# Five-layer graph network with edge sums, attention and max over nodes

A Trainium2 kernel in raw Bass, and a series of changes to it. Each change is traced through the code, then its result is given.

The kernel alternates `node_phase` layers with edge phases, after a prologue that derives indices and clears rows of `seeds` in HBM. A node layer runs 14 steps of seven 128-row blocks through `stepped`: SyncE loads and stores, GpSimd gathers and scatters rows, VectorE computes statistics and adds biases, ScalarE takes roots, scales rows into `xh` and copies transposes, and TensorE transposes `xh` and multiplies by `w` into `mm_ps`. Edge phases run 98 groups of 2048 edges, each as four quads, through `pipelined`. Many SBUF buffers have two halves chosen by the parity `h`, and inside a phase every hand-over between engines is a counted semaphore such as `xh_made`, `tr_made`, `mm_made` or `mm_used`. In a node layer the semaphores of the stepped loads, gathers, scatters and stores are split by half, so each wait on them asks for the full count of the DMAs issued on that half.

## The inputs

The reference program's inputs, by name, type and shape:

~~~text
x: float32 [12500, 128]
src: int32 [200000]
dst: int32 [200000]
edge_type_4: int32 [200000]
edge_weight: float32 [200000]
edge_weight1: float32 [200000, 1]
L0_gnn_W: float32 [128, 128]
L0_gnn_b: float32 [128]
L1_gnn_W_res: float32 [128, 128]
L1_gnn_W_msg: float32 [257, 128]
L1_gnn_b_msg: float32 [128]
L1_gnn_W_upd: float32 [256, 128]
L1_gnn_b_upd: float32 [128]
L2_gnn_Wq: float32 [128, 128]
L2_gnn_bq: float32 [128]
L2_gnn_Wk: float32 [128, 128]
L2_gnn_bk: float32 [128]
L2_gnn_Wv: float32 [128, 128]
L2_gnn_bv: float32 [128]
L2_gnn_Wr: float32 [128, 128]
L2_gnn_br: float32 [128]
L3_gnn_weight: float32 [5, 128, 128]
L3_gnn_bias: float32 [5, 128]
~~~

## The kernel

This version passes the check below. Parts that the changes do not touch are left out, as marked.

~~~python
from contextlib import ExitStack
import concourse.bass as bass
import numpy as np
from concourse import mybir
F32, BF16, I32, U32 = mybir.dt.float32, mybir.dt.bfloat16, mybir.dt.int32, mybir.dt.uint32
ALU, ACT, AX = mybir.AluOpType, mybir.ActivationFunctionType, mybir.AxisListType
P = 128
D = 128
N, E = 12500, 200000
QUAD = 4
QE = QUAD * P
TILES = 16
QUADS = TILES // QUAD
GE = TILES * P
GROUPS = -(-E // GE)
EP = GROUPS * GE
NT = EP // P
NB = -(-N // P)
NP = NB * P
STEP = 7
STEPS = NB // STEP
FB, FSTEP = 100, 10
HEADS, HC = 4, 32
RELS = 4
CHUNKS = -(-NT // P)
ACCS = 4
TW = D + HEADS
FAR = 3.0e38
EPS = 1e-5
def made(n):
    return n + 1
def free(n):
    return n - 1
def landed(k, dmas):
    return 16 * dmas * (k + 1)
def landed_before(k, dmas):
    return 16 * dmas * k
def any_yet(count):
    return not isinstance(count, int) or count > 0
# ... lines 40 to 68 left out
def stepped(eng, stages):
    last = STEPS // 2 - 1
    ahead = (1 + max(lead for _, lead in stages)) // 2
    def step(i, s):
        for stage, lead in stages:
            shift, h = divmod(s + lead, 2)
            k = i + shift
            if isinstance(k, int) and not 0 <= k <= last:
                continue
            stage(2 * k + h, h, k)
    for s in range(-max(lead for _, lead in stages), 2):
        step(0, s)
    with eng.Fori(1, last + 1 - ahead) as i:
        step(i, 0)
        step(i, 1)
    for s in range(2 * ahead):
        step(last + 1 - ahead, s)
# ... lines 86 to 102 left out
def at_group(stage):
    return lambda n, h, k, j: stage(n, h, k) if j == 0 else None
# ... lines 105 to 107 left out
class Memory:
# ... lines 109 to 111 left out
    def sb(self, name, shape, dt=F32):
        return self.ctx.enter_context(self.nc.sbuf_tensor(f"{self.phase}_{name}", shape, dt))
    def ps(self, name, shape):
        return self.ctx.enter_context(self.nc.psum_tensor(f"{self.phase}_{name}_psum", shape, F32))
    def sem(self, name):
        self.sems.append(self.nc.alloc_semaphore(name=f"{self.phase}_{name}"))
        return self.sems[-1]
# ... lines 119 to 124 left out
def edge_row(v, after, row, edge, part, part2):
# ... lines 126 to 129 left out
    after(v.tensor_tensor(row, part, part2, ALU.bitwise_or))
def by_step(flat, n):
    return flat.rearrange("(b p) f -> p b f", p=P)[:, bass.ds(n * STEP, STEP), :]
def row_to_all(row, n):
    return row[0:1, bass.ds(n * GE, GE)].broadcast_to([P, GE])
def prologue(nc, a, t, keep):
    with ExitStack() as ctx:
# ... lines 137 to 148 left out
        hist_ps, within_ps, total_ps = m.ps("hist", [P, FB]), m.ps("smaller", [P, FB]), m.ps("total", [P, FB])
        nid = m.sb("nid", [P, FB])
        spare = m.sb("spare", [P, NB])
        before, tile_of, within, rs = (m.sb(x, [P, FB]) for x in ("before", "tileof", "within", "rs"))
        tile_ix = m.sb("tileix", [P, FB], U32)
        stage = m.sb("stage", [P, 2, FSTEP], U32)
        rows = m.sb("rows", [P, 2, FSTEP, P], I32)
        junk2 = m.sb("junk2", [P, P])
        rs_next = m.sb("rsnext", [P, NB])
        edge, part, part2 = (m.sb(x, [P, NB], I32) for x in ("edge", "part", "part2"))
        zero = m.sb("zero", [P, TILES * D])
        consts_in, edges_in, more_in = m.sem("consts_in"), m.sem("edges_in"), m.sem("more_in")
        dve, zeroed, stored, rs_out, rs_in = m.sem("dve"), [m.sem("zeroed0"), m.sem("zeroed1")], m.sem("stored"), m.sem("rs_out"), m.sem("rs_in")
        within_made = m.sem("within_made")
        hot_made, hist_made, hist_copied, smaller_made = m.sem("hot_made"), m.sem("hist_made"), m.sem("hist_copied"), m.sem("smaller_made")
        zero_made, staged, counted = m.sem("zero_made"), m.sem("staged"), m.sem("counted")
        rows_in = [m.sem("rows_in0"), m.sem("rows_in1")]
        rows_ready = m.sem("rows_ready")
        block = ctx.enter_context(nc.Block())
        ROWS_READY = 3
        seeds = t["seeds"]
        @block.sync
        def _(sp):
            for to, of in ((nid, a["nid"]), (spare, a["spare"]), (keep.ident, a["ident"]), (keep.iota, a["iota"]), (keep.eps, a["eps"]), (first, a["first_pt"]), (place_row, a["place_row"]), (upper, a["upper"]), (keep.first_ix, a["dst_first"].rearrange("(g t) -> g t", t=TILES).bitcast(U32))):
                sp.dma_start(to[:, :], of).then_inc(consts_in, 16)
# ... lines 174 to 180 left out
            sp.wait_ge(rows_ready, ROWS_READY)
            sp.dma_start(t["same"].rearrange("o (g e) -> (o g) e", e=GE), same[:, :]).then_inc(stored, 16)
            sp.dma_start(t["far"].rearrange("o (g e) -> (o g) e", e=GE), far[:, :]).then_inc(stored, 16)
            sp.dma_start(t["seed"].rearrange("o (g e) -> (o g) e", e=GE), seed[:, :]).then_inc(stored, 16)
            sp.dma_start(t["digits"].rearrange("d (g e) -> g d e", e=GE), digits[:, :, :]).then_inc(stored, 16)
            sp.wait_ge(counted, 1)
            with nc.allow_non_contiguous_dma("a node's number per partition"):
                sp.dma_start(t["rs"][0:FB * P].rearrange("(b p) -> p b", p=P), rs[:, :]).then_inc(rs_out, 16)
                sp.wait_ge(rs_out, 16)
                sp.dma_start(rs_next[:, :], t["rs"][1:1 + NP].rearrange("(b p) -> p b", p=P)).then_inc(rs_in, 16)
            sp.wait_ge(stored, 16 * 4)
        @block.scalar
        def _(act):
            act.wait_ge(zero_made, 1)
            def clear(g, h, k):
                if any_yet(k):
                    act.wait_ge(zeroed[h], 16 * k)
                act.dma_start(seeds[bass.ds(g * GE, GE), :].rearrange("(p t) f -> p (t f)", p=P), zero[:, :]).then_inc(zeroed[h], 16)
            for g in range(2):
                clear(g, g, 0)
            with act.Fori(1, GROUPS // 2) as i:
                for h in range(2):
                    clear(2 * i + h, h, i)
            for h in range(2):
                act.wait_ge(zeroed[h], 16 * (GROUPS // 2))
        @block.tensor
        def _(pe):
            pe.wait_ge(hot_made, 1)
            for c in range(CHUNKS):
                mm = pe.matmul(hist_ps[:, :], low_hot[:, c, :], high_hot[:, c, :], start=c == 0, stop=c == CHUNKS - 1)
            mm.then_inc(hist_made, 1)
            pe.wait_ge(hist_copied, 1)
            pe.matmul(within_ps[:, :], upper[:, :], hist[:, :], start=True, stop=True)
            pe.matmul(total_ps[:, :], ones[:, :], hist[:, :], start=True, stop=True).then_inc(smaller_made, 1)
        @block.gpsimd
        def _(pool):
            def gather(n, h, k):
                pool_wait(pool, staged, made(n))
                for c in range(FSTEP):
                    pool.indirect_dma_start(out=rows[:, h, c, :], out_offset=None, in_=a["dst_tiles"][:, :], in_offset=bass.IndirectOffsetOnAxis(ap=stage[:, h, c:c + 1], axis=0)).then_inc(rows_in[h], 16)
            skewed(pool, FB // FSTEP, gather, lambda n, h, k: None)
        @block.vector
        def _(v):
            steps = 0
            def after(ins):
                nonlocal steps
                ins.then_inc(dve, 1)
                steps += 1
                v.wait_ge(dve, steps)
            v.memset(zero[:, :], 0.0).then_inc(zero_made, 1)
            after(v.memset(ones[:, :], 1.0))
            v.wait_ge(consts_in, 16 * 9)
# ... lines 233 to 251 left out
            after(v.tensor_tensor(same[:, :], cur[:, :], prev[:, :], ALU.is_equal))
            v.tensor_scalar(far[:, :], same[:, :], -1.0, FAR, ALU.add, ALU.mult).then_inc(rows_ready, 1)
            after(v.tensor_scalar(starts[:, :], same[:, :], -1.0, 1.0, ALU.mult, ALU.add))
            after(v.tensor_tensor(starts[:, :], starts[:, :], place[:, :], ALU.mult))
            v.tensor_tensor_scan(seed[:, :], inside[:, :], starts[:, :], 0.0, ALU.mult, ALU.max).then_inc(rows_ready, 1)
            v.wait_ge(more_in, 16 * 3)
            after(v.tensor_scalar(digit[:, :], src[:, :], 7, None, ALU.logical_shift_right))
# ... lines 259 to 262 left out
            def to_stage(n, h, k):
                if isinstance(n, int) and n < 2:
                    return
                v.wait_ge(rows_in[h], landed_before(k, FSTEP))
                v.tensor_copy(stage[:, h, :], tile_ix[:, bass.ds(n * FSTEP, FSTEP)]).then_inc(staged, 1)
            def count(n, h, k):
                v.wait_ge(rows_in[h], landed(k, FSTEP))
# ... lines 270 to 273 left out
            skewed(v, FB // FSTEP, to_stage, count)
            v.scalar_tensor_tensor(rs[:, :], tile_of[:, :], float(P), within[:, :], ALU.mult, ALU.add).then_inc(counted, 1)
            v.wait_ge(rs_in, 16)
            v.wait_ge(counted, 1)
            after(v.tensor_tensor(keep.has[:, :], rs_next[:, :], rs[:, 0:NB], ALU.is_gt))
# ... lines 279 to 286 left out
def seed_tiles(nc, t, keep, phase):
    with ExitStack() as ctx:
# ... lines 289 to 294 left out
        def _(pool):
            for c in range(TILES):
                pool.indirect_dma_start(out=rows[:, c, :], out_offset=None, in_=t["nodes"][:, :], in_offset=bass.IndirectOffsetOnAxis(ap=keep.first_ix[:, c:c + 1], axis=0)).then_inc(gathered, 16)
        @block.sync
        def _(sp):
            sp.wait_ge(gathered, 16 * TILES)
            sp.dma_start(firsts, rows[:, :, :]).then_inc(stored, 16)
            sp.wait_ge(stored, 16)
def node_phase(nc, a, t, keep, layer, out):
    ins = [["x"], ["x", "acc0", "acc1", "acc2", "acc3"], ["own", "upd"], ["own"], ["own"]][layer]
# ... lines 305 to 315 left out
        ins = [f"own{layer - 1}" if x == "own" else x for x in ins]
    outs = [(f"own{layer}" if x == "own" else x, c, w) for x, c, w in outs]
    with ExitStack() as ctx:
        m = Memory(nc, ctx, f"node{layer}")
        xin = [m.sb(f"in_{x}", [P, 2, STEP, D]) for x in ins]
        xh = m.sb("xh", [P, 2, STEP, D])
        last_ix, seed_ix = m.sb("last_ix", [P, 2, STEP], U32), m.sb("seed_ix", [P, 2, STEP], U32)
        if got:
            res = m.sb("res", [P, 2, STEP, got])
            resT = m.sb("resT", [P, STEP * P])
        if norm:
            stats, mv = m.sb("stats", [P, STEP, 6]), m.sb("mv", [P, STEP, 2])
            dev, inv, shift = m.sb("dev", [P, STEP]), m.sb("inv", [P, STEP]), m.sb("shift", [P, STEP])
        if layer == 2:
            wupd = m.sb("wupd", [P, D])
            upd_ps = [m.ps(f"upd{i}", [P, 1024]) for i in range(2)]
        if layer == 0:
            zero, zero_made, zeroed = m.sb("zero", [P, STEP * D]), m.sem("zero_made"), m.sem("zeroed")
        if layer == 3:
            den = m.sb("den", [P, STEP, HEADS])
        if cat:
            w, bias = m.sb("w", [P, cat]), m.sb("bias", [P, cat])
            xT = m.sb("xT", [P, 2, STEP * P])
            res_out = m.sb("out", [P, 2, STEP, cat])
            turns = 3 if layer < 2 else 1
            mm_ps = [m.ps(f"mm{i}", [P, 1024 if cat > 512 else 512]) for i in range(2 * turns)]
            def slot_of(h, b):
                return mm_ps[(h * STEP + b) % 2] if turns == 1 else mm_ps[turns * h + b % turns]
            def last_use(n, b):
                if turns == 1:
                    return STEP * n + b - 1
                return STEP * n + b - turns + 1 if b >= turns else STEP * (n - 1)
        tr_ps = m.ps("tr", [P, 1024])
        shift_made = m.sem("shift_made")
        weights_in, own_added = m.sem("weights_in"), m.sem("own_added")
        in_landed = [m.sem("in_landed0"), m.sem("in_landed1")]
        res_landed = [m.sem("res_landed0"), m.sem("res_landed1")]
        out_landed = [m.sem("out_landed0"), m.sem("out_landed1")]
        seeds_landed = [m.sem("seeds_landed0"), m.sem("seeds_landed1")]
        last_ix_made, seed_ix_made = m.sem("last_ix_made"), m.sem("seed_ix_made")
        xh_made, tr_made, xT_made = (m.sem(x) for x in ("xh_made", "tr_made", "xT_made"))
        mm_made, mm_used, dev_made, mv_made, dve = (m.sem(x) for x in ("mm_made", "mm_used", "dev_made", "mv_made", "dve"))
        pre_made, preT_made, upd_made, res_masked = (m.sem(x) for x in ("pre_made", "preT_made", "upd_made", "res_masked"))
        block = ctx.enter_context(nc.Block())
        n_out = len(outs) if outs else 1
        n_weights = (2 if cat else 0) + (layer == 2)
        @block.sync
        def _(sp):
            if cat:
                sp.dma_start(w[:, :], a[f"w{layer}"]).then_inc(weights_in, 16)
                sp.dma_start(bias[:, :], a[f"b{layer}"].rearrange("(o c) -> o c", o=1).broadcast_to([P, cat])).then_inc(weights_in, 16)
            if layer == 2:
                sp.dma_start(wupd[:, :], a["w_upd"]).then_inc(weights_in, 16)
            def load(n, h, k):
                if any_yet(free(n)):
                    sp.wait_ge(xh_made, free(n))
                for x, to in zip(ins, xin):
                    sp.dma_start(to[:, h, :, :], by_step(t[x], n)).then_inc(in_landed[h], 16)
            def store(n, h, k):
                if cat:
                    sp.wait_ge(mm_used, STEP * (n + 1))
                    for x, c, wd in outs:
                        sp.dma_start(by_step(t[x], n), res_out[:, h, :, c:c + wd]).then_inc(out_landed[h], 16)
                else:
                    sp.wait_ge(xh_made, made(n))
                    sp.dma_start(by_step(out, n), xh[:, h, :, :]).then_inc(out_landed[h], 16)
            stepped(sp, [(load, 3), (store, 0)])
            for h in range(2):
                sp.wait_ge(out_landed[h], landed(STEPS // 2 - 1, n_out))
        @block.gpsimd
        def _(pool):
            table = {2: "sum1", 3: "sum2", 4: "max3"}.get(layer)
            def gather(n, h, k):
                pool_wait(pool, last_ix_made, made(n))
                if any_yet(free(n)):
                    pool_wait(pool, pre_made if layer == 2 else xh_made, free(n))
                for b in range(STEP):
                    pool.indirect_dma_start(out=res[:, h, b, :], out_offset=None, in_=t[table][:, :], in_offset=bass.IndirectOffsetOnAxis(ap=last_ix[:, h, b:b + 1], axis=0)).then_inc(res_landed[h], 16)
            def scatter(n, h, k):
                pool_wait(pool, seed_ix_made, made(n))
                pool_wait(pool, mm_used, STEP * (n + 1))
                for b in range(STEP):
                    pool.indirect_dma_start(out=t["seeds"][:, :], out_offset=bass.IndirectOffsetOnAxis(ap=seed_ix[:, h, b:b + 1], axis=0), in_=res_out[:, h, b, seeded:seeded + D], in_offset=None).then_inc(seeds_landed[h], 16)
            if got or seeded is not None:
                stepped(pool, ([(gather, 3)] if got else []) + ([(scatter, 0)] if seeded is not None else []))
            if seeded is not None:
                for h in range(2):
                    pool_wait(pool, seeds_landed[h], landed(STEPS // 2 - 1, STEP))
        @block.tensor
        def _(pe):
            if n_weights:
                pe.wait_ge(weights_in, 16 * n_weights)
            if own is not None:
                pe.wait_ge(own_added, 1)
            def update(n, h, k):
                pe.wait_ge(res_masked, made(n))
                if any_yet(free(n)):
                    pe.wait_ge(xT_made, free(n))
                for b in range(STEP):
                    mm = pe.transpose(tr_ps[:, b * P:(b + 1) * P], res[:, h, b, :], keep.ident[:, :])
                mm.then_inc(pre_made, 1)
                pe.wait_ge(preT_made, made(n))
                if any_yet(free(n)):
                    pe.wait_ge(xh_made, free(n))
                for b in range(STEP):
                    mm = pe.matmul(upd_ps[h][:, b * P:(b + 1) * P], resT[:, b * P:(b + 1) * P], wupd[:, :], start=True, stop=True)
                mm.then_inc(upd_made, 1)
            def turn(n, h, k):
                pe.wait_ge(xh_made, made(n))
                if any_yet(made(n - 1)):
                    pe.wait_ge(xT_made, made(n - 1))
                for b in range(STEP):
                    mm = pe.transpose(tr_ps[:, b * P:(b + 1) * P], xh[:, h, b, :], keep.ident[:, :])
                mm.then_inc(tr_made, 1)
            def multiply(n, h, k):
                pe.wait_ge(xT_made, made(n))
                for b in range(STEP):
                    if any_yet(last_use(n, b)):
                        pe.wait_ge(mm_used, last_use(n, b))
                    slot = slot_of(h, b)
                    rows = xT[:, h, b * P:(b + 1) * P]
                    for c in range(0, cat, 512):
                        mm = pe.matmul(slot[:, c:min(cat, c + 512)], rows, w[:, c:min(cat, c + 512)], start=True, stop=True)
                    mm.then_inc(mm_made, 1)
            if cat:
                stepped(pe, [(multiply, 0)] + ([(update, 2)] if layer == 2 else []) + [(turn, 1)])
        @block.scalar
        def _(act):
            def last_indices(n, h, k):
                if any_yet(landed_before(k, STEP)):
                    act.wait_ge(res_landed[h], landed_before(k, STEP))
                act.copy(last_ix[:, h, :], keep.last_ix[:, bass.ds(n * STEP, STEP)]).then_inc(last_ix_made, 1)
            def seed_indices(n, h, k):
                if any_yet(landed_before(k, STEP)):
                    act.wait_ge(seeds_landed[h], landed_before(k, STEP))
                act.copy(seed_ix[:, h, :], keep.seed_ix[:, bass.ds(n * STEP, STEP)]).then_inc(seed_ix_made, 1)
            def copy_sums(n, h, k):
                act.wait_ge(pre_made, made(n))
                if any_yet(made(n - 1)):
                    act.wait_ge(upd_made, made(n - 1))
                act.copy(resT[:, :], tr_ps[:, 0:STEP * P]).then_inc(preT_made, 1)
            def root_and_copy(n, h, k):
                if norm:
                    act.wait_ge(mv_made, made(n))
                    act.activation(dev[:, :], mv[:, :, 1], ACT.Sqrt, bias=keep.eps[:, :]).then_inc(dev_made, 1)
                    act.wait_ge(shift_made, made(n))
                    if cat:
                        if any_yet(free(n)):
                            act.wait_ge(tr_made, free(n))
                    else:
                        if any_yet(landed_before(k, n_out)):
                            act.wait_ge(out_landed[h], landed_before(k, n_out))
                    for b in range(STEP):
                        rows = act.activation(xh[:, h, b, :], xin[0][:, h, b, :], ACT.Identity, scale=inv[:, b:b + 1], bias=shift[:, b:b + 1])
                    rows.then_inc(xh_made, 1)
                if cat:
                    act.wait_ge(tr_made, made(n))
                    if any_yet(STEP * free(n)):
                        act.wait_ge(mm_made, STEP * free(n))
                    act.copy(xT[:, h, :], tr_ps[:, 0:STEP * P]).then_inc(xT_made, 1)
            def clear_sums(n, h, k):
                for acc in range(ACCS):
                    act.dma_start(by_step(t[f"acc{acc}"][0:NP, :], n), zero[:, :].rearrange("p (b f) -> p b f", f=D)).then_inc(zeroed, 16)
            if layer == 0:
                act.wait_ge(zero_made, 1)
                for acc in range(ACCS):
                    act.dma_start(t[f"acc{acc}"][NP:NP + P, :], zero[:, 0:D]).then_inc(zeroed, 16)
            stepped(act, ([(last_indices, 3)] if got else []) + ([(copy_sums, 2)] if layer == 2 else []) + [(root_and_copy, 1)]
                    + ([(seed_indices, 0)] if seeded is not None else []) + ([(clear_sums, 0)] if layer == 0 else []))
            if layer == 0:
                act.wait_ge(zeroed, 16 * ACCS * (STEPS + 1))
        @block.vector
        def _(v):
            if layer == 0:
                v.memset(zero[:, :], 0.0).then_inc(zero_made, 1)
            if cat:
                v.wait_ge(weights_in, 16 * n_weights)
            if own is not None:
                v.tensor_tensor(w[:, own:own + D], w[:, own:own + D], keep.ident[:, :], ALU.add).then_inc(own_added, 1)
            chain = {0: 0, 1: 6, 2: 4, 3: 7, 4: 4}[layer]
            done = 0
            def after(ins, n):
                nonlocal done
                ins.then_inc(dve, 1)
                done += 1
                v.wait_ge(dve, chain * n + done)
            def mask(n, h, k):
                v.wait_ge(res_landed[h], landed(k, STEP))
                return v.tensor_tensor(res[:, h, :, :], res[:, h, :, :], has_of(n).broadcast_to([P, STEP, D]), ALU.mult)
            def mask_sums(n, h, k):
                mask(n, h, k).then_inc(res_masked, 1)
            def has_of(n):
                return keep.has[:, bass.ds(n * STEP, STEP)].unsqueeze(2)
            def normalise(n, h, k):
# ... lines 510 to 513 left out
                if layer == 0:
                    if any_yet(free(n)):
                        v.wait_ge(tr_made, free(n))
                    v.tensor_copy(xh[:, h, :, :], y).then_inc(xh_made, 1)
                    return
                if layer == 1:
# ... lines 520 to 535 left out
                    after(mask(n, h, k), n)
                    after(v.tensor_tensor(y, y, res[:, h, :, :], ALU.add), n)
                for b in range(STEP):
                    st = v.bn_stats(stats[:, b, :], y[:, b, :])
                after(st, n)
                if any_yet(made(n - 1)):
                    v.wait_ge(dev_made, made(n - 1))
                v.nop(nofuse=True)
                for b in range(STEP):
                    ag = v.bn_aggr(mv[:, b, :], stats[:, b, :])
                ag.then_inc(mv_made, 1)
                v.wait_ge(dev_made, made(n))
                if any_yet(made(n - 1)):
                    v.wait_ge(xh_made, made(n - 1))
                after(v.reciprocal(inv[:, :], dev[:, :]), n)
                v.scalar_tensor_tensor(shift[:, :], mv[:, :, 0], -1.0, inv[:, :], ALU.mult, ALU.mult).then_inc(shift_made, 1)
                assert done == chain, (layer, done)
            def add_bias(n, h, k):
                if any_yet(landed_before(k, n_out)):
                    v.wait_ge(out_landed[h], landed_before(k, n_out))
                if seeded is not None:
                    if any_yet(landed_before(k, STEP)):
                        v.wait_ge(seeds_landed[h], landed_before(k, STEP))
                for b in range(STEP):
                    v.wait_ge(mm_made, STEP * n + b + 1)
                    v.tensor_tensor(res_out[:, h, b, :], slot_of(h, b)[:, 0:cat], bias[:, :], ALU.add).then_inc(mm_used, 1)
            if layer == 2:
                stepped(v, [(add_bias, 0), (mask_sums, 2), (normalise, 1)])
            else:
                stepped(v, [(normalise, 1)] + ([(add_bias, 0)] if cat else []))
def edges_sum0(nc, a, t, keep):
    with ExitStack() as ctx:
        m = Memory(nc, ctx, "edge0")
        seeds, seed = m.sb("seeds", [P, 2, TILES, D]), m.sb("seed", [P, 2, GE], BF16)
        spread = m.sb("spread", [P, 2, GE])
        digits, w = m.sb("digits", [2, 2, GE], BF16), m.sb("w", [P, 2, TILES])
        srcf, dup, flag, ix = m.sb("srcf", [P, 2, TILES]), m.sb("dup", [P, 2, TILES]), m.sb("flag", [P, TILES]), m.sb("ix", [P, 2, TILES], U32)
        away = m.sb("away", [P, TILES])
# ... lines 574 to 585 left out
        PER_ACC = TILES // ACCS
        EDGE_DMAS = 3 + QUADS
        IX_STEPS = 3
        @block.sync
        def _(sp):
            for to, of in ((lower, a["lower"]), (trash, a["trash"]), (place_value_in, a["place_value"])):
                sp.dma_start(to[:, :], of).then_inc(consts_in, 16)
            def load(n, h, k):
                if any_yet(QUADS * free(n)):
                    sp.wait_ge(weighted_made, QUADS * free(n))
                sp.dma_start(seed[:, h, :], row_to_all(t["seed"], n)).then_inc(edges_in[h], 16)
                sp.dma_start(digits[:, h, :], t["digits"][:, bass.ds(n * GE, GE)]).then_inc(edges_in[h], 16)
                sp.dma_start(w[:, h, :], a["w_pt"][:, bass.ds(n * TILES, TILES)]).then_inc(edges_in[h], 16)
            def load_seeds(n, h, k, j):
                if any_yet(QUADS * (n - 2) + j + 1):
                    sp.wait_ge(row_made, QUADS * (n - 2) + j + 1)
                sp.dma_start(seeds[:, h, j * QUAD:(j + 1) * QUAD, :].rearrange("p t f -> p (t f)"), by_group(t["seeds"][0:EP, :], n)[:, j * QUAD * D:(j + 1) * QUAD * D]).then_inc(edges_in[h], 16)
            pipelined(sp, [(load_seeds, 0), (at_group(load), 0)])
        @block.gpsimd
        def _(pool):
            def add(n, h, k, j):
                if j == 0:
                    pool_wait(pool, ix_made, made(n))
                pool_wait(pool, sums_made, QUADS * n + j + 1)
                for c in range(QUAD):
                    e = j * QUAD + c
                    if any_yet(16 * (PER_ACC * n + e // ACCS)):
                        pool_wait(pool, added[e % ACCS], 16 * (PER_ACC * n + e // ACCS))
                    pool.indirect_dma_start(out=t[f"acc{e % ACCS}"][:, :], out_offset=bass.IndirectOffsetOnAxis(ap=ix[:, h, e:e + 1], axis=0), in_=sums[:, h, e, :], in_offset=None, compute_op=ALU.add).then_inc(added[e % ACCS], 16)
            pipelined(pool, [(add, 0)])
            for k in range(ACCS):
                pool_wait(pool, added[k], 16 * PER_ACC * GROUPS)
        @block.tensor
        def _(pe):
            pe.wait_ge(place_value_made, 1)
            def spread_quad(n, h, k, j):
# ... lines 622 to 625 left out
                if any_yet(free(q)):
                    pe.wait_ge(equal_made, free(q))
                pe.matmul(src_ps[j % 2][:, :], place_value[:, :], digits[:, h, j * QE:(j + 1) * QE], start=True, stop=True).then_inc(src_made, 1)
                if any_yet(free(q)):
                    pe.wait_ge(weighted_made, free(q))
# ... lines 631 to 645 left out
        def _(act):
            def weigh(n, h, k, j):
                q = QUADS * n + j
                if j == 0:
                    act.wait_ge(edges_in[h], landed(k, EDGE_DMAS))
                act.wait_ge(row_made, made(q))
                if any_yet(free(q)):
                    act.wait_ge(sum_made, free(q))
                for c in range(QUAD):
                    e = j * QUAD + c
                    ins = act.activation(weighted[:, j % 2, c, :], row_ps[j % 2][:, c * D:(c + 1) * D], ACT.Copy, scale=w[:, h, e:e + 1])
                ins.then_inc(weighted_made, 1)
            def copy_sums(n, h, k, j):
                act.wait_ge(sum_made, made(QUADS * n + j))
                if j == 0 and any_yet(free(n)):
                    for s in added:
                        act.wait_ge(s, 16 * PER_ACC * free(n))
                act.copy(sums[:, h, j * QUAD:(j + 1) * QUAD, :], sum_ps[j % 2][:, :].rearrange("p (c f) -> p c f", f=D)).then_inc(sums_made, 1)
            pipelined(act, [(weigh, 0), (copy_sums, 1)])
        @block.vector
        def _(v):
            v.wait_ge(consts_in, 16 * 3)
            v.tensor_copy(place_value[:, :], place_value_in[:, :]).then_inc(place_value_made, 1)
            def spread_group(n, h, k):
# ... lines 670 to 672 left out
                v.tensor_copy(srcf[:, h, :], keep.src_ix[:, bass.ds(n * TILES, TILES)])
                v.tensor_scalar(spread[:, h, :], seed[:, h, :], keep.iota[:, 0:1], None, ALU.is_equal).then_inc(spread_made, 1)
            def compare(n, h, k, j):
                q = QUADS * n + j
# ... lines 677 to 680 left out
                own = srcf[:, h, j * QUAD:(j + 1) * QUAD].unsqueeze(2).broadcast_to([P, QUAD, P])
                v.tensor_tensor(equal[:, j % 2, :, :], src_ps[j % 2][:, :].rearrange("p (c f) -> p c f", f=P), own, ALU.is_equal).then_inc(equal_made, 1)
            def count(n, h, k, j):
                q = QUADS * n + j
                v.wait_ge(equal_made, made(q))
                if any_yet(q):
                    v.wait_ge(dup_made, q)
                v.tensor_tensor(masked[:, :, :], equal[:, j % 2, :, :], lower[:, :].unsqueeze(1).broadcast_to([P, QUAD, P]), ALU.mult).then_inc(masked_made, 1)
                v.wait_ge(masked_made, made(q))
                v.tensor_reduce(dup[:, h, j * QUAD:(j + 1) * QUAD], masked[:, :, :], AX.X, ALU.add).then_inc(dup_made, 1)
            def indices(n, h, k):
                v.wait_ge(dup_made, QUADS * n + QUADS)
                if any_yet(n):
                    v.wait_ge(ix_made, n)
                v.tensor_scalar(away[:, :], srcf[:, h, :], -1.0, trash[:, 0:1], ALU.mult, ALU.add).then_inc(ix_step, 1)
                v.tensor_scalar(flag[:, :], dup[:, h, :], 0.0, None, ALU.is_gt).then_inc(ix_step, 1)
                v.wait_ge(ix_step, IX_STEPS * n + 2)
                v.tensor_tensor(flag[:, :], flag[:, :], away[:, :], ALU.mult).then_inc(ix_step, 1)
                v.wait_ge(ix_step, IX_STEPS * n + 3)
                for s in added:
                    if any_yet(16 * PER_ACC * free(n)):
                        v.wait_ge(s, 16 * PER_ACC * free(n))
                v.tensor_tensor(ix[:, h, :], flag[:, :], srcf[:, h, :], ALU.add).then_inc(ix_made, 1)
            pipelined(v, [(at_group(spread_group), -2), (compare, 0), (count, 0), (at_group(indices), 3)])
class Gathered:
# ... lines 706 to 713 left out
    def gather(self, pool, table, rows_read):
        def gather_quad(n, h, k, j):
# ... lines 716 to 719 left out
            for e in range(j * QUAD, (j + 1) * QUAD):
                pool.indirect_dma_start(out=self.rows[:, h, e, :], out_offset=None, in_=table[:, :], in_offset=bass.IndirectOffsetOnAxis(ap=self.ix[:, h, e:e + 1], axis=0)).then_inc(self.rows_in[h][j], 16)
        pipelined(pool, [(gather_quad, 0)])
    def first_indices(self, act, all_ix):
        for n in range(2):
            act.copy(self.ix[:, n, :], all_ix[:, n * TILES:(n + 1) * TILES]).then_inc(self.ix_made, 1)
    def next_indices(self, act, all_ix, n, h, k, j):
        if j == QUADS - 1 and (not isinstance(n, int) or n + 2 < GROUPS):
            for s in self.rows_in[h]:
                act.wait_ge(s, landed(k, QUAD))
            act.copy(self.ix[:, h, :], all_ix[:, bass.ds(n * TILES + 2 * TILES, TILES)]).then_inc(self.ix_made, 1)
def edges_sum1(nc, a, t, keep):
    with ExitStack() as ctx:
# ... lines 733 to 743 left out
        def _(sp):
            sp.dma_start(w_dist[:, :], a["w_dist"]).then_inc(consts_in, 16)
            def load(n, h, k):
                if any_yet(QUADS * free(n)):
                    sp.wait_ge(run_made, QUADS * free(n))
                sp.dma_start(seed[:, h, :], row_to_all(t["seed"], n)).then_inc(g.edges_in[h], 16)
                sp.dma_start(seeds[:, h, :, :].rearrange("p t f -> p (t f)"), by_group(t["seeds"][0:EP, :], n)).then_inc(g.edges_in[h], 16)
                sp.dma_start(same[:, h, :], row_to_all(t["same"], n)).then_inc(g.edges_in[h], 16)
                sp.dma_start(dist[:, h, :], a["ed_row"][:, bass.ds(n * GE, GE)]).then_inc(g.edges_in[h], 16)
            def store(n, h, k):
                sp.wait_ge(out_made, QUADS * made(n))
                sp.dma_start(by_group(t["sum1"], n), g.out[:, h, :, :].rearrange("p t f -> p (t f)")).then_inc(g.stored[h], 16)
            two_ahead(sp, GROUPS, load, store)
            for h in range(2):
                sp.wait_ge(g.stored[h], landed(GROUPS // 2 - 1, 1))
        @block.gpsimd
        def _(pool):
            g.gather(pool, t["a1"], pre_made)
# ... lines 762 to 790 left out
        def _(act):
            def relu(n, h, k, j):
                q = QUADS * n + j
                act.wait_ge(pre_made, made(q))
                if any_yet(free(q)):
                    act.wait_ge(run_made, free(q))
                act.activation(msg[:, j % 2, :], msg_ps[j % 2][:, :], ACT.Relu).then_inc(msg_made, 1)
                g.next_indices(act, keep.src_ix, n, h, k, j)
            def copy_out(n, h, k, j):
                if j == 0 and any_yet(landed_before(k, 1)):
                    act.wait_ge(g.stored[h], landed_before(k, 1))
                act.wait_ge(turned, made(QUADS * n + j))
                act.copy(g.out[:, h, j * QUAD:(j + 1) * QUAD, :], turn_ps[j % 2][:, :].rearrange("p (c f) -> p c f", f=D)).then_inc(out_made, 1)
            g.first_indices(act, keep.src_ix)
            pipelined(act, [(relu, 0), (copy_out, 1)])
        @block.vector
        def _(v):
            v.memset(run[:, 1, QE - 1:QE], 0.0).then_inc(zeroed, 1)
            v.wait_ge(zeroed, 1)
            def spread_group(n, h, k):
                v.wait_ge(g.edges_in[h], landed(k, g.edge_dmas))
                if any_yet(QUADS * free(n)):
                    v.wait_ge(pre_made, QUADS * free(n))
                v.tensor_scalar(spread[:, h, :], seed[:, h, :], keep.iota[:, 0:1], None, ALU.is_equal).then_inc(spread_made, 1)
            def scan(n, h, k, j):
                q = QUADS * n + j
                v.wait_ge(msg_made, made(q))
                if any_yet(free(q)):
                    v.wait_ge(turned, free(q))
                if any_yet(q):
                    v.wait_ge(run_made, q)
                v.tensor_tensor_scan(run[:, j % 2, :], same[:, h, j * QE:(j + 1) * QE], msg[:, j % 2, :], run[:, (j - 1) % 2, QE - 1:QE], ALU.mult, ALU.add).then_inc(run_made, 1)
            pipelined(v, [(at_group(spread_group), -1), (scan, 0)])
# ... lines 824 to 832 left out
        def _(sp):
            def load(n, h, k):
                if any_yet(QUADS * free(n)):
                    sp.wait_ge(run_made, QUADS * free(n))
                sp.nop(nofuse=True)
                sp.dma_start(far[:, h, :], row_to_all(t["far"], n)).then_inc(g.edges_in[h], 16)
            def store(n, h, k):
                sp.wait_ge(out_made, QUADS * made(n))
                sp.dma_start(by_group(t["max3"], n), g.out[:, h, :, :].rearrange("p t f -> p (t f)")).then_inc(g.stored[h], 16)
            two_ahead(sp, GROUPS, load, store)
            for h in range(2):
                sp.wait_ge(g.stored[h], landed(GROUPS // 2 - 1, 1))
        @block.gpsimd
        def _(pool):
            g.gather(pool, t["rel"], turned_in)
        @block.tensor
        def _(pe):
            def turn_in(n, h, k, j):
                q = QUADS * n + j
                pe.wait_ge(g.rows_in[h][j], landed(k, QUAD))
                if any_yet(free(q)):
                    pe.wait_ge(run_made, free(q))
                for c in range(QUAD):
                    mm = pe.transpose(in_ps[j % 2][:, c * P:(c + 1) * P], g.rows[:, h, j * QUAD + c, :], keep.ident[:, :])
                mm.then_inc(turned_in, 1)
            def turn_out(n, h, k, j):
                q = QUADS * n + j
                pe.wait_ge(run_made, made(q))
                if any_yet(free(q)):
                    pe.wait_ge(out_made, free(q))
                for c in range(QUAD):
                    mm = pe.transpose(turn_ps[j % 2][:, c * P:(c + 1) * P], run[:, j % 2, c * P:(c + 1) * P], keep.ident[:, :])
                mm.then_inc(turned, 1)
            pipelined(pe, [(turn_in, 0), (turn_out, 1)])
        @block.scalar
        def _(act):
            def copy_out(n, h, k, j):
                if j == 0 and any_yet(landed_before(k, 1)):
                    act.wait_ge(g.stored[h], landed_before(k, 1))
                act.wait_ge(turned, made(QUADS * n + j))
                act.copy(g.out[:, h, j * QUAD:(j + 1) * QUAD, :], turn_ps[j % 2][:, :].rearrange("p (c f) -> p c f", f=D)).then_inc(out_made, 1)
                g.next_indices(act, keep.rel_ix, n, h, k, j)
            g.first_indices(act, keep.rel_ix)
            pipelined(act, [(copy_out, 0)])
        @block.vector
        def _(v):
            v.memset(run[:, 1, QE - 1:QE], 0.0).then_inc(zeroed, 1)
            v.wait_ge(zeroed, 1)
            def scan(n, h, k, j):
                q = QUADS * n + j
                if j == 0:
                    v.wait_ge(g.edges_in[h], landed(k, 1))
                v.wait_ge(turned_in, made(q))
                if any_yet(free(q)):
                    v.wait_ge(turned, free(q))
                if any_yet(q):
                    v.wait_ge(run_made, q)
                v.tensor_tensor_scan(run[:, j % 2, :], far[:, h, j * QE:(j + 1) * QE], in_ps[j % 2][:, :], run[:, (j - 1) % 2, QE - 1:QE], ALU.add, ALU.max).then_inc(run_made, 1)
            pipelined(v, [(scan, 0)])
# ... lines 892 to 911 left out
        def _(sp):
            sp.dma_start(heads[:, :], a["heads"]).then_inc(consts_in, 16)
            sp.dma_start(negident[:, :], a["negident"]).then_inc(consts_in, 16)
            def load(n, h, k):
                if any_yet(QUADS * free(n)):
                    sp.wait_ge(fall_made, QUADS * free(n))
                sp.dma_start(seed[:, h, :], row_to_all(t["seed"], n)).then_inc(g.edges_in[h], 16)
                sp.dma_start(seeds[:, h, :, :].rearrange("p t f -> p (t f)"), by_group(t["seeds"][0:EP, :], n)).then_inc(g.edges_in[h], 16)
                sp.dma_start(far[:, h, :], row_to_all(t["far"], n)).then_inc(g.edges_in[h], 16)
            def store(n, h, k):
                sp.wait_ge(num_out, QUADS * made(n))
                sp.wait_ge(den_out, QUADS * made(n))
                sp.dma_start(by_group(t["sum2"], n), g.out[:, h, :, :].rearrange("p t f -> p (t f)")).then_inc(g.stored[h], 16)
            two_ahead(sp, GROUPS, load, store)
            for h in range(2):
                sp.wait_ge(g.stored[h], landed(GROUPS // 2 - 1, 1))
        @block.gpsimd
        def _(pool):
            g.gather(pool, t["kv"], v_turned)
# ... lines 931 to 1076 left out
def build(nc, a, out):
    ctx = ExitStack()
    with ctx:
        def dram(name, shape, dt=F32):
            return nc.dram_tensor(name, shape, dt, kind="Internal").ap()
# ... lines 1082 to 1162 left out
def kernel(**inputs):
# ... lines 1164 to 1167 left out
    a = {k[3:]: nc.dram_tensor(k, v.shape, mybir.dt.from_np(v.dtype), kind="ExternalInput").ap() for k, v in arrays.items()}
    out = nc.dram_tensor("out", (NP, D), F32, kind="ExternalOutput").ap()
# ... lines 1170 to 1173 left out
~~~

## The check

Each version is built for the chip and then run in the instruction-level simulator with its race detector on. The run must end, and the outputs must be finite and agree with the reference within bounds. A version can fail by a data race (a PSUM bank conflict among them), a semaphore race, a deadlock, NaN or inf, wrong values, a read of memory that it has not written, or a refusal by the build. The simulator fills memory that was never written with NaN and refuses most reads of bytes that still belong to an earlier tile.

## Change 1, to the kernel above

~~~diff
--- before.py
+++ after.py
@@ -325,7 +325,7 @@
             resT = m.sb("resT", [P, STEP * P])
         if norm:
             stats, mv = m.sb("stats", [P, STEP, 6]), m.sb("mv", [P, STEP, 2])
-            dev, inv, shift = m.sb("dev", [P, STEP]), m.sb("inv", [P, STEP]), m.sb("shift", [P, STEP])
+            dev, inv = m.sb("dev", [P, STEP]), m.sb("inv", [P, STEP])
         if layer == 2:
             wupd = m.sb("wupd", [P, D])
             upd_ps = [m.ps(f"upd{i}", [P, 1024]) for i in range(2)]
@@ -337,16 +337,8 @@
             w, bias = m.sb("w", [P, cat]), m.sb("bias", [P, cat])
             xT = m.sb("xT", [P, 2, STEP * P])
             res_out = m.sb("out", [P, 2, STEP, cat])
-            turns = 3 if layer < 2 else 1
-            mm_ps = [m.ps(f"mm{i}", [P, 1024 if cat > 512 else 512]) for i in range(2 * turns)]
-            def slot_of(h, b):
-                return mm_ps[(h * STEP + b) % 2] if turns == 1 else mm_ps[turns * h + b % turns]
-            def last_use(n, b):
-                if turns == 1:
-                    return STEP * n + b - 1
-                return STEP * n + b - turns + 1 if b >= turns else STEP * (n - 1)
+            mm_ps = [m.ps(f"mm{i}", [P, 1024 if cat > 512 else 512]) for i in range(2)]
         tr_ps = m.ps("tr", [P, 1024])
-        shift_made = m.sem("shift_made")
         weights_in, own_added = m.sem("weights_in"), m.sem("own_added")
         in_landed = [m.sem("in_landed0"), m.sem("in_landed1")]
         res_landed = [m.sem("res_landed0"), m.sem("res_landed1")]
@@ -430,9 +422,9 @@
             def multiply(n, h, k):
                 pe.wait_ge(xT_made, made(n))
                 for b in range(STEP):
-                    if any_yet(last_use(n, b)):
-                        pe.wait_ge(mm_used, last_use(n, b))
-                    slot = slot_of(h, b)
+                    if any_yet(STEP * n + b - 1):
+                        pe.wait_ge(mm_used, STEP * n + b - 1)
+                    slot = mm_ps[(h * STEP + b) % 2]
                     rows = xT[:, h, b * P:(b + 1) * P]
                     for c in range(0, cat, 512):
                         mm = pe.matmul(slot[:, c:min(cat, c + 512)], rows, w[:, c:min(cat, c + 512)], start=True, stop=True)
@@ -458,16 +450,6 @@
                 if norm:
                     act.wait_ge(mv_made, made(n))
                     act.activation(dev[:, :], mv[:, :, 1], ACT.Sqrt, bias=keep.eps[:, :]).then_inc(dev_made, 1)
-                    act.wait_ge(shift_made, made(n))
-                    if cat:
-                        if any_yet(free(n)):
-                            act.wait_ge(tr_made, free(n))
-                    else:
-                        if any_yet(landed_before(k, n_out)):
-                            act.wait_ge(out_landed[h], landed_before(k, n_out))
-                    for b in range(STEP):
-                        rows = act.activation(xh[:, h, b, :], xin[0][:, h, b, :], ACT.Identity, scale=inv[:, b:b + 1], bias=shift[:, b:b + 1])
-                    rows.then_inc(xh_made, 1)
                 if cat:
                     act.wait_ge(tr_made, made(n))
                     if any_yet(STEP * free(n)):
@@ -545,10 +527,16 @@
                     ag = v.bn_aggr(mv[:, b, :], stats[:, b, :])
                 ag.then_inc(mv_made, 1)
                 v.wait_ge(dev_made, made(n))
-                if any_yet(made(n - 1)):
-                    v.wait_ge(xh_made, made(n - 1))
                 after(v.reciprocal(inv[:, :], dev[:, :]), n)
-                v.scalar_tensor_tensor(shift[:, :], mv[:, :, 0], -1.0, inv[:, :], ALU.mult, ALU.mult).then_inc(shift_made, 1)
+                if cat:
+                    if any_yet(free(n)):
+                        v.wait_ge(tr_made, free(n))
+                else:
+                    if any_yet(landed_before(k, n_out)):
+                        v.wait_ge(out_landed[h], landed_before(k, n_out))
+                for b in range(STEP):
+                    last = v.tensor_scalar(xh[:, h, b, :], y[:, b, :], mv[:, b, 0:1], inv[:, b:b + 1], ALU.subtract, ALU.mult)
+                last.then_inc(xh_made, 1)
                 assert done == chain, (layer, done)
             def add_bias(n, h, k):
                 if any_yet(landed_before(k, n_out)):
@@ -558,7 +546,7 @@
                         v.wait_ge(seeds_landed[h], landed_before(k, STEP))
                 for b in range(STEP):
                     v.wait_ge(mm_made, STEP * n + b + 1)
-                    v.tensor_tensor(res_out[:, h, b, :], slot_of(h, b)[:, 0:cat], bias[:, :], ALU.add).then_inc(mm_used, 1)
+                    v.tensor_tensor(res_out[:, h, b, :], mm_ps[(h * STEP + b) % 2][:, 0:cat], bias[:, :], ALU.add).then_inc(mm_used, 1)
             if layer == 2:
                 stepped(v, [(add_bias, 0), (mask_sums, 2), (normalise, 1)])
             else:
~~~

It drops `shift` and `shift_made`, has VectorE write `xh` in `normalise` with one subtract-and-multiply instead of ScalarE in `root_and_copy`, and fixes `mm_ps` at two slots in every layer. Two things are to be checked: whether each write of `mv`, `inv` and `xh` follows the last read of the old contents, and whether `multiply` refills an `mm_ps` slot only after `add_bias` has read it.

`mv` has two readers. ScalarE's `Sqrt` takes column 1 and raises `dev_made`, and step n's `bn_aggr` stands behind `v.wait_ge(dev_made, made(n - 1))`. The new `tensor_scalar` takes column 0 on VectorE itself, whose queue the Trainium skill ("PSUM — Partial Sum Buffer") gives as strict FIFO, and `after(st, n)` lies between it and the next `bn_aggr`. `inv` is now written and read by VectorE alone, with that same wait between. The half of `xh` used at step n was last read by `turn` of step n-2, which raises `tr_made` to n-1; `v.wait_ge(tr_made, free(n))` asks for n-1. Without `cat` the reader is the store, and `out_landed[h]` at 16k covers that half's k stores.

Number blocks q = 7n + b. With n = 2k + h, q and `h * STEP + b` share parity, so block q takes slot q mod 2, last filled by block q-2. `mm_used` at q-1 means blocks 0 to q-2 have been read. `add_bias` uses the same index, after `mm_made` reaches q+1.

Verdict: it passes the check.

Result: the version passed the check.

## Change 2, on top of change 1

~~~diff
--- before.py
+++ after.py
@@ -24,6 +24,7 @@
 RELS = 4
 CHUNKS = -(-NT // P)
 ACCS = 4
+ACC_ROWS = (NP + P) // P
 TW = D + HEADS
 FAR = 3.0e38
 EPS = 1e-5
@@ -330,7 +331,7 @@
             wupd = m.sb("wupd", [P, D])
             upd_ps = [m.ps(f"upd{i}", [P, 1024]) for i in range(2)]
         if layer == 0:
-            zero, zero_made, zeroed = m.sb("zero", [P, STEP * D]), m.sem("zero_made"), m.sem("zeroed")
+            zero, zero_made, zeroed = m.sb("zero", [P, TILES * D]), m.sem("zero_made"), m.sem("zeroed")
         if layer == 3:
             den = m.sb("den", [P, STEP, HEADS])
         if cat:
@@ -397,8 +398,6 @@
         def _(pe):
             if n_weights:
                 pe.wait_ge(weights_in, 16 * n_weights)
-            if own is not None:
-                pe.wait_ge(own_added, 1)
             def update(n, h, k):
                 pe.wait_ge(res_masked, made(n))
                 if any_yet(free(n)):
@@ -455,17 +454,16 @@
                     if any_yet(STEP * free(n)):
                         act.wait_ge(mm_made, STEP * free(n))
                     act.copy(xT[:, h, :], tr_ps[:, 0:STEP * P]).then_inc(xT_made, 1)
-            def clear_sums(n, h, k):
-                for acc in range(ACCS):
-                    act.dma_start(by_step(t[f"acc{acc}"][0:NP, :], n), zero[:, :].rearrange("p (b f) -> p b f", f=D)).then_inc(zeroed, 16)
             if layer == 0:
                 act.wait_ge(zero_made, 1)
-                for acc in range(ACCS):
-                    act.dma_start(t[f"acc{acc}"][NP:NP + P, :], zero[:, 0:D]).then_inc(zeroed, 16)
+                for k in range(ACCS):
+                    for lo in range(0, ACC_ROWS, TILES):
+                        wd = min(TILES, ACC_ROWS - lo)
+                        act.dma_start(t[f"acc{k}"].rearrange("(p t) f -> p (t f)", p=P)[:, lo * D:(lo + wd) * D], zero[:, 0:wd * D]).then_inc(zeroed, 16)
             stepped(act, ([(last_indices, 3)] if got else []) + ([(copy_sums, 2)] if layer == 2 else []) + [(root_and_copy, 1)]
-                    + ([(seed_indices, 0)] if seeded is not None else []) + ([(clear_sums, 0)] if layer == 0 else []))
+                    + ([(seed_indices, 0)] if seeded is not None else []))
             if layer == 0:
-                act.wait_ge(zeroed, 16 * ACCS * (STEPS + 1))
+                act.wait_ge(zeroed, 16 * ACCS * -(-ACC_ROWS // TILES))
         @block.vector
         def _(v):
             if layer == 0:
~~~

It removes TensorE's wait on `own_added`, and clears the accumulators before the stepped loop in blocks of up to `TILES` rows per partition instead of stepwise in `clear_sums`. Two things are to be checked: whether the addition of `keep.ident` into `w` still precedes every read of `w` in `multiply`, and whether the new DMAs cover every accumulator row and match the final count on `zeroed`.

VectorE issues the addition of `keep.ident` once, ahead of all its stages. TensorE first reads `w` in `multiply` of step 0, behind `pe.wait_ge(xT_made, made(n))`. ScalarE raises `xT_made` after `tr_made` is 1; `turn` raises `tr_made` after `pe.wait_ge(xh_made, made(n))`. In the version it starts from, VectorE raises `xh_made` in every layer, from an instruction queued behind the addition. VectorE is strict FIFO (the Trainium skill, "TensorE: Matmul & The Clock Gate"), so that chain orders the addition before the read.

`NP` is 12544, so `ACC_ROWS` is 12672 / 128 = 99, and `"(p t) f -> p (t f)"` gives partition p of a 12672-row table rows 99p to 99p+98. `lo` takes 0, 16, ..., 96: six pieces of 16 rows and one of 3, together 99. The removed code covered 98 blocks plus one, the same 12672 rows. The source is at most 2048 columns of `zero`, filled whole before `zero_made`. Four tables times seven DMAs times 16 is 448, and `16 * ACCS * -(-ACC_ROWS // TILES)` is 448.

Verdict: it passes the check.

Result: the version passed the check.

## Change 3, to the kernel above

~~~diff
--- before.py
+++ after.py
@@ -430,9 +430,9 @@
             def multiply(n, h, k):
                 pe.wait_ge(xT_made, made(n))
                 for b in range(STEP):
-                    if any_yet(last_use(n, b)):
-                        pe.wait_ge(mm_used, last_use(n, b))
-                    slot = slot_of(h, b)
+                    if any_yet(STEP * n + b - 1):
+                        pe.wait_ge(mm_used, STEP * n + b - 1)
+                    slot = mm_ps[(h * STEP + b) % 2]
                     rows = xT[:, h, b * P:(b + 1) * P]
                     for c in range(0, cat, 512):
                         mm = pe.matmul(slot[:, c:min(cat, c + 512)], rows, w[:, c:min(cat, c + 512)], start=True, stop=True)
~~~

In `multiply` it replaces `last_use` and `slot_of` with a written-out wait on `mm_used` and a slot index that alternates between two `mm_ps` tensors. Two things are to be checked: whether the wait on `mm_used` covers the last read of the slot about to be written, and whether `add_bias` reads the `mm_ps` tensor that `multiply` wrote for the same block in every layer.

Block q = 7n + b of `multiply` now goes to `mm_ps[(h * STEP + b) % 2]`, which is slot q mod 2. Its previous filler is block q-2, and `mm_used` at q-1 says that `add_bias` has passed blocks 0 to q-2. The count fits the alternation, provided that `add_bias` read that slot.

`add_bias` still reads `slot_of(h, b)`. From layer 2 on `turns` is 1 and both indices agree. In layer 0 `turns` is 3, so the read is `mm_ps[turns * h + b % turns]`. That layer does multiply, since its `normalise` waits on `tr_made`, which only `turn` under `if cat:` raises. In step 0, b = 0 and b = 1 agree. For b = 2, `multiply` waits for `mm_used` 1, writes `mm_ps[0]` and raises `mm_made` to 3; `add_bias` passes and reads `mm_ps[2]`, which nothing in this phase has written.

A second fault follows: block 3 is written to `mm_ps[1]` but read from `mm_ps[0]`, which block 4 may be filling. VectorE meets block 2's read first.

Verdict: it reads memory that it has not written, or goes out of bounds.

Result: the version read memory that it had not written, or went out of bounds.

~~~text
RuntimeError: Attempt to read data for psum tensor node0_mm2_psum (id: 6) accessed memory that's potentially conflicting with
  - pro_total_psum (line 115, 
~~~

## Change 4, on top of change 2

~~~diff
--- before.py
+++ after.py
@@ -23,6 +23,7 @@
 HEADS, HC = 4, 32
 RELS = 4
 CHUNKS = -(-NT // P)
+ZEROS_AHEAD = 3
 ACCS = 4
 ACC_ROWS = (NP + P) // P
 TW = D + HEADS
@@ -159,7 +160,7 @@
         edge, part, part2 = (m.sb(x, [P, NB], I32) for x in ("edge", "part", "part2"))
         zero = m.sb("zero", [P, TILES * D])
         consts_in, edges_in, more_in = m.sem("consts_in"), m.sem("edges_in"), m.sem("more_in")
-        dve, zeroed, stored, rs_out, rs_in = m.sem("dve"), [m.sem("zeroed0"), m.sem("zeroed1")], m.sem("stored"), m.sem("rs_out"), m.sem("rs_in")
+        dve, zeroed, stored, rs_out, rs_in = m.sem("dve"), m.sem("zeroed"), m.sem("stored"), m.sem("rs_out"), m.sem("rs_in")
         within_made = m.sem("within_made")
         hot_made, hist_made, hist_copied, smaller_made = m.sem("hot_made"), m.sem("hist_made"), m.sem("hist_copied"), m.sem("smaller_made")
         zero_made, staged, counted = m.sem("zero_made"), m.sem("staged"), m.sem("counted")
@@ -193,17 +194,15 @@
         @block.scalar
         def _(act):
             act.wait_ge(zero_made, 1)
-            def clear(g, h, k):
-                if any_yet(k):
-                    act.wait_ge(zeroed[h], 16 * k)
-                act.dma_start(seeds[bass.ds(g * GE, GE), :].rearrange("(p t) f -> p (t f)", p=P), zero[:, :]).then_inc(zeroed[h], 16)
-            for g in range(2):
-                clear(g, g, 0)
-            with act.Fori(1, GROUPS // 2) as i:
-                for h in range(2):
-                    clear(2 * i + h, h, i)
-            for h in range(2):
-                act.wait_ge(zeroed[h], 16 * (GROUPS // 2))
+            def clear(g):
+                if any_yet(g - ZEROS_AHEAD):
+                    act.wait_ge(zeroed, 16 * (g - ZEROS_AHEAD))
+                act.dma_start(seeds[bass.ds(g * GE, GE), :].rearrange("(p t) f -> p (t f)", p=P), zero[:, :]).then_inc(zeroed, 16)
+            for g in range(ZEROS_AHEAD + 1):
+                clear(g)
+            with act.Fori(ZEROS_AHEAD + 1, GROUPS) as g:
+                clear(g)
+            act.wait_ge(zeroed, 16 * GROUPS)
         @block.tensor
         def _(pe):
             pe.wait_ge(hot_made, 1)
@@ -340,7 +339,7 @@
             res_out = m.sb("out", [P, 2, STEP, cat])
             mm_ps = [m.ps(f"mm{i}", [P, 1024 if cat > 512 else 512]) for i in range(2)]
         tr_ps = m.ps("tr", [P, 1024])
-        weights_in, own_added = m.sem("weights_in"), m.sem("own_added")
+        weights_in = m.sem("weights_in")
         in_landed = [m.sem("in_landed0"), m.sem("in_landed1")]
         res_landed = [m.sem("res_landed0"), m.sem("res_landed1")]
         out_landed = [m.sem("out_landed0"), m.sem("out_landed1")]
@@ -425,8 +424,12 @@
                         pe.wait_ge(mm_used, STEP * n + b - 1)
                     slot = mm_ps[(h * STEP + b) % 2]
                     rows = xT[:, h, b * P:(b + 1) * P]
-                    for c in range(0, cat, 512):
-                        mm = pe.matmul(slot[:, c:min(cat, c + 512)], rows, w[:, c:min(cat, c + 512)], start=True, stop=True)
+                    mm = pe.matmul(slot[:, 0:min(cat, 512)], rows, w[:, 0:min(cat, 512)], start=True, stop=own is None or own >= 512)
+                    if own is not None and own < 512:
+                        mm = pe.matmul(slot[:, own:own + D], rows, keep.ident[:, :], start=False, stop=True)
+                    if cat > 512:
+                        pe.matmul(slot[:, 512:cat], rows, w[:, 512:cat], start=True, stop=False)
+                        mm = pe.matmul(slot[:, own:own + D], rows, keep.ident[:, :], start=False, stop=True)
                     mm.then_inc(mm_made, 1)
             if cat:
                 stepped(pe, [(multiply, 0)] + ([(update, 2)] if layer == 2 else []) + [(turn, 1)])
@@ -470,8 +473,6 @@
                 v.memset(zero[:, :], 0.0).then_inc(zero_made, 1)
             if cat:
                 v.wait_ge(weights_in, 16 * n_weights)
-            if own is not None:
-                v.tensor_tensor(w[:, own:own + D], w[:, own:own + D], keep.ident[:, :], ALU.add).then_inc(own_added, 1)
             chain = {0: 0, 1: 6, 2: 4, 3: 7, 4: 4}[layer]
             done = 0
             def after(ins, n):
~~~

It clears `seeds` through a single `zeroed` semaphore with `ZEROS_AHEAD` clears ahead, and adds the own term by an accumulating matmul with `keep.ident` instead of changing `w`. Two things are to be checked: whether each intermediate wait on `zeroed` identifies which clears have landed, and whether each identity matmul accumulates onto its own columns of `slot` for every `own` and `cat`.

`GROUPS` is 98. `clear` for g = 0 to 3 finds `g - ZEROS_AHEAD` at most 0, so four DMAs are issued with no wait, all on the one `zeroed`. The loop's first trip, g = 4, waits for `zeroed` at 16 * (4 - 3) = 16, meant as "clear 0 has landed". Source and destination both have an outermost dimension of 128, so each DMA runs on 16 engines, each adding 1 as it finishes. Per the Trainium skill ("DMA: Bandwidth & Descriptors"), DMAs in flight on one semaphore fill each other's count: four engines finishing all four clears give 16 while clear 0 is unfinished on twelve. The count can be anything up to 64 at that wait, so different clears can meet it: a semaphore race.

A chip would take no harm: the clears write zeros from a constant tile to disjoint rows, and only the last wait, 16 * 98, guards them.

At the second place each identity matmul, with `start=False`, follows a `start=True` matmul over its bank: the first bank for `own` below 512, the second for 512 and above. The race decides without it.

Verdict: it fails with a semaphore race.

Result: the version failed with a semaphore race.

~~~text
SemaphoreRace: Activation (I-12855) waits for semaphore $104 pro_zeroed >= 16, which can be met by Activation (I-81) (incremented it to 16) and also by Activation (I-84) (incremented it to 64): on hardware the wait may pass after either.
~~~

## Change 5, on top of change 1

~~~diff
--- before.py
+++ after.py
@@ -397,8 +397,6 @@
         def _(pe):
             if n_weights:
                 pe.wait_ge(weights_in, 16 * n_weights)
-            if own is not None:
-                pe.wait_ge(own_added, 1)
             def update(n, h, k):
                 pe.wait_ge(res_masked, made(n))
                 if any_yet(free(n)):
~~~

It removes TensorE's wait on `own_added` at the start of `node_phase`, leaving VectorE's addition of `keep.ident` into `w` and its increment in place. Two things are to be checked: whether the waits up to `xT_made` order that addition before the first read of `w` in `multiply`, and whether `own_added` may be incremented with no engine waiting on it.

TensorE reads `w` only in `multiply`, as the moving operand behind `pe.wait_ge(xT_made, made(n))`; for step 0 that asks for 1. ScalarE raises `xT_made` with its copy of `tr_ps`, after `act.wait_ge(tr_made, made(n))`. `turn` raises `tr_made` after `pe.wait_ge(xh_made, made(n))`. `xh_made` comes from VectorE in every layer of the version it starts from: from `tensor_copy` in layer 0 and from the last `tensor_scalar` elsewhere.

VectorE issues the addition into `w` before `stepped` starts any `normalise`. Its queue is strict FIFO, so when a `normalise` instruction completes and raises `xh_made` to 1, the addition queued ahead of it is done. The addition's own input is covered by `v.wait_ge(weights_in, 16 * n_weights)`. The chain reaches TensorE before its first read, and later steps only read `w`.

`own_added` is raised once, to 1, by that addition. An increment blocks no engine, and no other wait in `node_phase` names this semaphore, so no count shifts and nothing is left parked.

Verdict: it passes the check.

Result: the version passed the check.
